# A change to a kernel

A Trainium2 kernel in raw Bass. Each change is traced through the code before it is run; then its result is given, and at the end why.

## The inputs

The reference program's inputs, by name, type and shape:

~~~text
x: float32 [64, 32, 256]
cond_2048: float32 [64, 256]
L0_cond_W_ih: float32 [256, 768]
L0_cond_W_hh: float32 [256, 768]
L0_cond_b_ih: float32 [768]
L0_cond_b_hh: float32 [768]
L0_attn_Wq: float32 [2048, 256]
L0_attn_Wk: float32 [2048, 256]
L0_attn_Wv: float32 [2048, 256]
L0_attn_Wo: float32 [256, 2048]
L0_attn_gq: float32 [128]
L0_attn_gk: float32 [128]
L0_cond2_b: float32 [256]
L0_ffn_w_gate: float32 [1024, 256]
L0_ffn_w_up: float32 [1024, 256]
L0_ffn_w_down: float32 [256, 1024]
L0_ffn_ln_weight: float32 [1024]
L1_cond_W_emb: float32 [256, 512]
L1_cond_b_emb: float32 [512]
L1_cond_g_norm: float32 [256]
L1_cond_W_qkv: float32 [256, 768]
L1_cond_g_q: float32 [16]
L1_cond_g_k: float32 [16]
L1_cond_W_out: float32 [256, 256]
L1_attn_gamma: float32 [256]
L1_attn_Wq: float32 [256, 2048]
L1_attn_Wkv: float32 [256, 256]
L1_attn_Wo: float32 [2048, 256]
L1_ffn_w_fc: float32 [1024, 256]
L1_ffn_w_proj: float32 [256, 1024]
~~~

## The kernel

This version passes the check below. Parts that the changes do not touch are left out, as marked.

~~~python
from contextlib import ExitStack
import numpy as np
import concourse.bass as bass
from concourse import mybir
F32 = mybir.dt.float32
BF16 = mybir.dt.bfloat16
I32 = mybir.dt.int32
ALU = mybir.AluOpType
ACT = mybir.ActivationFunctionType
AX = mybir.AxisListType
P = 128
B, T, D = 64, 32, 256
KD = D // P
H, HD = 16, 128
CD = 16
F = 1024
KF = F // P
GB = P // T
NA = 8
HALF = 2
BA = B // NA
TA = BA * T
GA = TA // P
# ... lines 24 to 51 left out
        self.sem, self.per_trip, self.n = sem, per_trip, 0
# ... lines 53 to 61 left out
def layers(nc, io, out):
    with ExitStack() as ctx:
# ... lines 64 to 82 left out
        w_big = sb("w_big", [P, 4, KD * H * HD])
        gru_mem = sb("gru_mem", [P, 2 * H * TA])
# ... lines 85 to 88 left out
        x1_late = w_big[:, 2, 3328:3840].rearrange("p (g n) -> p g n", g=GA)
        x2 = w_big[:, 2, 2048:2560].rearrange("p (g n) -> p g n", g=GA)
# ... lines 91 to 93 left out
        down_q = ffn_mem[:, 2 * F:3 * F].bitcast(BF16).rearrange("p (k n) -> p k n", k=KF)
        ln_row = ffn_mem[:, 3 * F:4 * F]
        fc_t = ffn_mem[:, 0:2 * F].rearrange("p (k n) -> p k n", k=KD)
        proj_t = ffn_mem[:, 2 * F:4 * F].rearrange("p (k n) -> p k n", k=KF)
# ... lines 98 to 102 left out
        psum = ctx.enter_context(nc.psum_tensor("psum", [P, 8, 512], F32))
        def bank(b):
            return psum[:, b, :]
# ... lines 106 to 113 left out
        def carve(area, n):
            o = carve_at[0]
            carve_at[0] += n
            return area[:, o:o + n]
# ... lines 118 to 132 left out
        w5_tmp = [area.rearrange("p (j n) -> p j n", j=GROUP) for area in
# ... lines 134 to 136 left out
        late = W5_PARTS[-1][0]
        rest = work[:, 0:RC]
        rest_abs = work[:, 12800:12800 + RC]
        rest_tmp = [w_big[:, 2, u * GROUP * RC:(u + 1) * GROUP * RC].rearrange("p (j n) -> p j n", j=GROUP) for u in range(2)]
# ... lines 141 to 144 left out
        def w5_piece(q):
            return gru_mem[:, (q - late) * PC:(q - late + 1) * PC] if q >= late else w5[:, q * PC:(q + 1) * PC]
# ... lines 147 to 160 left out
        head_ss = work[:, 9216:9216 + TA]
        p_rows = work[:, 9728:10240]
        att_t = work[:, 10240:10752].rearrange("p (e i) -> p e i", i=T)
        o_t = gru_mem[:, 0:H * TA].rearrange("p (h n) -> p h n", h=H)
# ... lines 165 to 174 left out
        def hidden_bufs(area):
            return (area[:, 0:1024], area[:, 1024:2048], area[:, 2048:2560].bitcast(BF16),
                    area[:, 2560:3072].bitcast(BF16).rearrange("p (f n) -> p f n", f=KF), area[:, 3072:4096])
        hid_of = [hidden_bufs(gru_mem[:, 4096:8192]), hidden_bufs(w_big[:, 3, :])]
        y_max, y_scale, gate_a, up_a = (stats[:, 320 + 4 * j:320 + 4 * j + GA] for j in range(4))
        h_ss, h_ms, h_r, h_max, h_rc, h_f, *h_as = (stats[:, 336 + j:337 + j] for j in range(6 + GA))
        w_all = w_big[:, :, :].rearrange("p w n -> p (w n)")
# ... lines 182 to 206 left out
        NC = GA * 2 * H
        c_ms, c_r, c_tmp = (stats[:, 8 + NC * j:8 + NC * (j + 1)] for j in range(3))
        c_max, c_sum, r_max, r_sum = (stats[:, 208 + 16 * j:224 + 16 * j] for j in range(4))
        l_bn = stats[:, 272:272 + 6 * GA].rearrange("p (g n) -> p g n", g=GA)
        l_mean, l_var, l_d, l_ms, l_r, l_b = (stats[:, 288 + GA * j:288 + GA * (j + 1)] for j in range(6))
        xl = work[:, 8704:9216].rearrange("p (g n) -> p g n", g=GA)
        xl_t = work[:, 9216:9728].rearrange("p (k n) -> p k n", k=KD)
        k_rot = work[:, 9728:10240].rearrange("p (s n) -> p s n", s=2)
        mask_bf = sb("mask_bf", [P, T], BF16)
        p1_t = work[:, 10496:11520].rearrange("p (g n) -> p g n", g=GA)
        r_att = work[:, 11520:12544].rearrange("p (g e j) -> p g e j", g=GA, j=T)
        q_cos = gru_mem[:, 0:4096].rearrange("p (h n) -> p h n", h=H)
        q_sin = gru_mem[:, 4096:8192].rearrange("p (h n) -> p h n", h=H)
        w5_back = [h_all.rearrange("p k b t -> p (k b t)")[:, n * 512:(n + 1) * 512] for n in range(7)] + [w_emb[:, 512:1024]]
        x3_buf = work[:, 12544:13056].rearrange("p (g n) -> p g n", g=GA)
# ... lines 222 to 228 stand in the diff
            (sem(n) for n in ("const_in", "gru_in", "steps_in", "emb_in", "raw_in", "w5_in", "wqk_in", "wv_in", "wo_in", "x_in",
                                      "x2_out", "v_in"))
        v_out = [sem(f"v_out{j}") for j in range(2)]
        v_sum, v_kept = tally("v_sum", 0), tally("v_kept", 0)
        const_on = tally("const_on", 0)
        raw_sum_on, raw_sum_all, prep_step = tally("raw_sum_on", 0), tally("raw_sum_all", 0), tally("prep_step", 0)
        ternary_on = tally("ternary_on", 0)
        shr_top = tally("shr_top", NG)
        shr_pre, shr_raised, shr_cut, rest_on, sq_on, w5_based, w5_on, shr_err, in_step, out_step = \
            (tally(n, k) for n, k in (("shr_pre", 1), ("shr_raised", NG), ("shr_cut", NG), ("rest_on", NG), ("sq_on", NG),
                                      ("w5_based", 1), ("w5_on", 1), ("shr_err", NG), ("in_step", 4), ("out_step", 10)))
        rest_based, rest_set, rest_sq, rest_sum, rest_done = \
            (tally(n, 0) for n in ("rest_based", "rest_set", "rest_sq", "rest_sum", "rest_done"))
        w5_turned, w5_kept = tally("w5_turned", 0), tally("w5_kept", 0)
        bias_in, hid_in, rows_in = sem("bias_in"), sem("hid_in"), sem("rows_in")
# ... lines 244 to 265 left out
        wa_in, wb_in, w_out_in, xc_in, xr_in, y_out = (sem(n) for n in ("wa_in", "wb_in", "w_out_in", "xc_in", "xr_in", "y_out"))
# ... lines 267 to 280 left out
                ("o1_on", BA), ("wo1_sum", GA), ("x3_on", GA)))
        x3_turned, xt2_on, conv2_on, fc_sum, relu_on, h2_on, res_on, pj_sum, y_on = \
            (tally(n, k) for n, k in (
                ("x3_turned", 1), ("xt2_on", 1), ("conv2_on", 2 * T), ("fc_sum", KF), ("relu_on", KF), ("h2_on", KF),
                ("res_on", 1), ("pj_sum", 1), ("y_on", 1)))
        c_step, r_step = tally("c_step", 26), tally("r_step", 11)
        block = ctx.enter_context(nc.Block())
        def x1_of(c):
            return x1 if c % 2 else x1_late
        def hid_bufs(c):
            return hid_of[isinstance(c, int) and c == NA - 1]
        def o1_of(c):
            return o1_first if isinstance(c, int) and c == 0 else o1_t
        def rows_of(c):
            return first_rows if isinstance(c, int) and c == 0 else x_c
# ... lines 296 to 302 stand in the diff
            return 2 if isinstance(c, int) and c == 0 else 4
        def cqk_bank(c, g):
            return 3 - g if isinstance(c, int) and c == 0 else 5
        def cv_out(c, g):
            return bank(2 if isinstance(c, int) and c == 0 else 4)[:, g * D:(g + 1) * D]
        def pj_out(c, g):
            return bank(6 + g)[:, 0:D] if isinstance(c, int) and c == NA - 1 else bank(6)[:, g * D:(g + 1) * D]
        def own_squares(c):
            return isinstance(c, int) and c >= NA - 2
        def co_bank(c):
            return 2 if isinstance(c, int) and c == 0 else 6
        def cw_bank(c):
            return 5 if isinstance(c, int) and c == 0 else 7
        def wo1_bank(g):
            return 3 if g else 5
# ... lines 318 to 323 left out
        def _(sp):
# ... lines 325 to 335 left out
            sp.dma_start(w_big[:, 2, :], io["Wv"]).then_inc(wv_in, 16)
            for j, src in enumerate(("Wq", "Wk")):
                sp.dma_start(w_big[:, j, :], io[src]).then_inc(wqk_in, 16)
            sp.dma_start(w_big[:, 3, :], io["Wo"]).then_inc(wo_in, 16)
# ... lines 340 to 345 left out
            def store_w5(n):
# ... lines 347 to 350 left out
                sp.dma_start(w5_dram[:, begin * PC:end * PC], gru_mem[:, 0:(end - begin) * PC] if begin == late else
# ... lines 352 to 355 left out
            with sp.Fori(0, 10) as pair:
                store_values(pair)
            store_w5(0)
            with sp.Fori(0, 4) as before:
# ... lines 360 to 378 left out
            def chunk(i, tail, ffn):
                if tail:
                    store_x2(i - 2)
                if ffn:
# ... lines 383 to 413 left out
            with sp.Fori(0, NA - 3) as last:
                chunk(last + 2, True, True)
            last_chunk(NA - 1)
            sp.wait_ge(x2_on.sem, GA * NA)
            sp.dma_start(out[:, GA * (NA - 1):GA * NA, :], x2).then_inc(y_out, 16)
            sp.wait_ge(y_out, 16)
# ... lines 420 to 426 left out
            def store(c):
                sp.wait_ge(y_on.sem, c + 1)
                sp.dma_start(out[:, bass.ds(c * GA, GA), :], y_buf).then_inc(y_out, 16)
# ... lines 430 to 432 left out
            with sp.Fori(0, NA - 4) as c:
# ... lines 434 to 441 left out
            for g in range(GA):
                sp.wait_ge(y_on.sem, NA + g)
                sp.dma_start(out[:, GA * (NA - 1) + g:GA * (NA - 1) + g + 1, :], y_buf[:, g:g + 1, :]).then_inc(y_out, 16)
            sp.wait_ge(y_out, (NA + 2) * 16)
        @block.tensor
        def _(pe):
# ... lines 448 to 466 left out
            def value_tile(pair, n, parts=range(KD)):
# ... lines 468 to 472 left out
                for k in parts:
                    for j in range(2):
                        mm = pe.matmul(bank(4 + n)[j * B:(j + 1) * B, :], h_all[:, k, :, 2 * pair + j],
                                       w_big[:, 2, k * H * HD + n * 512:k * H * HD + (n + 1) * 512],
# ... lines 477 to 508 left out
            def qk_tiles(i, u, tiles):
                for n in tiles:
# ... lines 511 to 513 left out
                    for o in range(HP):
                        at = (u * HU + pair * HP + o) * HD
                        for k in range(KD):
                            mm = pe.matmul(bank(n % 2)[:, o * TA:(o + 1) * TA],
                                           w_big[:, s, k * H * HD + at:k * H * HD + at + HD],
# ... lines 519 to 521 left out
            def square_sums(unit, pair):
# ... lines 523 to 525 left out
                for s in range(2):
                    for o in range(HP):
                        r = slice((2 * s + o) * T, (2 * s + o + 1) * T)
                        mm = pe.matmul(bank(2)[r, 0:TA], picks[:, PAIRS - 1 - pair:PAIRS - 1 - pair + T],
                                       sq[:, pair % 2 * 2 + s, o * TA:(o + 1) * TA],
                                       start=(pair == 0), stop=(pair == PAIRS - 1))
                mm.then_inc(pick_sum.sem, 1)
            def turn_squares(unit):
                pe.wait_ge(ss_kept.sem, unit + 1)
                for g in range(GA):
                    mm = pe.transpose(bank(2)[:, TA + g * P:TA + (g + 1) * P], head_ss[:, g * P:(g + 1) * P], ident[:])
# ... lines 537 to 570 left out
            def down_turn(c, g):
# ... lines 572 to 576 left out
                for f in range(KF):
                    mm = pe.transpose(bank_bf(6)[:, f * P:(f + 1) * P], hid_q[:, f * P:(f + 1) * P], ident_bf[:])
                mm.then_inc(hq_turned.sem, 1)
            def down(c, g):
# ... lines 581 to 585 left out
                for f in range(KF):
                    mm = pe.matmul(bank(7)[:, 0:D], hq_t[:, f, :], down_q[:, f, :], start=(f == 0), stop=(f == KF - 1))
                mm.then_inc(down_sum.sem, 1)
            def turn_x1(c):
                pe.wait_ge(x1_on.sem, GA * c + GA)
                for k in range(KD):
                    for g in range(GA):
                        mm = pe.transpose(bank(3)[:, k * TA + g * P:k * TA + (g + 1) * P],
# ... lines 594 to 602 left out
            def turn_yq(c):
                pe.wait_ge(yq_on.sem, c + 1)
                for k in range(KD):
                    for g in range(GA):
                        mm = pe.transpose(bank_bf(7)[:, k * TA + g * P:k * TA + (g + 1) * P],
                                          yq[:, g * D + k * P:g * D + (k + 1) * P], ident_bf[:])
                mm.then_inc(yq_turned.sem, 1)
            def residual(c, groups, heads=range(H)):
                for g in groups:
                    for h in heads:
                        mm = pe.matmul(wo_out(c, g), o_t[:, h, g * P:(g + 1) * P],
                                       w_big[:, 3, h * D:(h + 1) * D], start=(h == 0), stop=(h == H - 1))
                    if heads[-1] == H - 1:
                        mm.then_inc(wo_sum.sem, 1)
            def chunk(i):
                c = i - 1
                first, tail, ffn = i == 0, i >= 2, i >= 1
# ... lines 620 to 628 left out
                if ffn:
# ... lines 630 to 638 left out
                if ffn:
# ... lines 640 to 647 left out
                if ffn:
# ... lines 649 to 676 left out
                if ffn:
# ... lines 678 to 683 left out
                if ffn:
# ... lines 685 to 764 left out
            def turn_w5(tiles):
                for n in tiles:
# ... lines 767 to 814 left out
            def q_heads(c, heads):
                for h in heads:
                    if h == 2:
                        pe.wait_ge(v1_on.sem, c + 1)
                    elif h == 3:
                        pe.wait_ge(kr_on.sem, c + 1)
                    elif h >= 4:
                        pe.wait_ge(q_on.sem, H * c + h - 3)
                    for k in range(KD):
                        mm = pe.matmul(bank((h + 2) % 4)[:, 0:TA], wq1[:, k, h * HD:(h + 1) * HD], xl_t[:, k, :],
                                       start=(k == 0), stop=(k == KD - 1))
                    mm.then_inc(qh_sum.sem, 1)
# ... lines 827 to 835 left out
                                       k_rot[:, s, tok], q[:, :, tok], start=False, stop=(s == 1))
                mm.then_inc(sc_sum.sem, 1)
            def rot_outputs(c, g):
                pe.wait_ge(p1_on.sem, GA * c + g + 1)
                for b in range(GB):
                    n = g * GB + b
                    if n >= 4:
                        pe.wait_ge(o1_on.sem, BA * c + n - 3)
                    rows = slice(b * T, (b + 1) * T)
                    pe.matmul(bank((2 + n) % 4), v1[rows, g, :], p1_t[rows, g, :], start=True, stop=True)\
                        .then_inc(pv1_sum.sem, 1)
            def rot_project(c, g, heads):
                pe.wait_ge(o1_on.sem, BA * c + (BA if g else GB))
                for h in heads:
                    mm = pe.matmul(bank(wo1_bank(g))[:, 0:D], o1_of(c)[:, h, g * P:(g + 1) * P], wo1[:, h, :],
# ... lines 851 to 862 stand in the diff
                for k in range(KD):
                    for g in range(GA):
                        mm = pe.transpose(dst[:, k * TA + g * P:k * TA + (g + 1) * P], src[:, g, k * P:(k + 1) * P], ident[:])
                return mm
            def turn_x3(c):
                pe.wait_ge(x3_on.sem, GA * c + GA)
                channels_first(bank(7), ffn1(c)[0]).then_inc(x3_turned.sem, 1)
            def turn_rows(c):
                pe.wait_ge(xn_on.sem, c + 1)
                if not (isinstance(c, int) and c == 0):
                    pe.wait_ge(cz_on.sem, GA * c)
                channels_first(bank(row_bank(c)), xn).then_inc(xn_turned.sem, 1)
            def pj(c, groups):
                if 0 in groups:
                    pe.wait_ge(h2_on.sem, KF * c + KF)
                for g in groups:
                    for f in range(KF):
                        mm = pe.matmul(pj_out(c, g), h2_t[:, f, g * P:(g + 1) * P], proj_t[:, f, :],
                                       start=(f == 0), stop=(f == KF - 1))
                    if isinstance(c, int) and c == NA - 1:
                        mm.then_inc(pj_sum.sem, 1)
                if GA - 1 in groups and not (isinstance(c, int) and c == NA - 1):
                    mm.then_inc(pj_sum.sem, 1)
            def chunk1(i, cond, rot, ffn, prep, late):
                ci, ni = i + 1, i - 1
                begun = isinstance(i, int) and i == 0
                e = NA - 1
# ... lines 890 to 897 stand in the diff
                    pe.wait_ge(xnt_on.sem, ci + 1)
                    cond_qk(ci, 0)
                if ffn and rot:
                    turn_x3(ni)
                if rot:
                    pe.wait_ge(xlt_on.sem, i + 1)
                    for j in range(2):
                        for k in range(KD):
                            mm = pe.matmul(bank(1)[:, j * TA:(j + 1) * TA], w_kv[:, k, j * HD:(j + 1) * HD], xl_t[:, k, :],
                                           start=(k == 0), stop=(k == KD - 1))
                    mm.then_inc(kv_sum.sem, 1)
                if begun:
                    turn_y(e)
                if cond:
                    pe.wait_ge(cqkv_kept.sem, 3 * ci + 1)
                    cond_qk(ci, 1)
                if rot:
                    for g in range(GA):
                        for k in range(KD):
                            mm = pe.matmul(bank(0)[:, g * HD:(g + 1) * HD], xl_t[:, k, g * P:(g + 1) * P],
                                           w_kv[:, k, 2 * HD:3 * HD], start=(k == 0), stop=(k == KD - 1))
                    mm.then_inc(kv_sum.sem, 1)
                    q_heads(i, range(0, 2))
                if cond:
                    cond_v(ci)
                if begun:
                    q_heads(i, range(2, 4))
                    turn_yq(e)
                    q_heads(i, range(4, 6))
                    pe.wait_ge(yqt_on.sem, e + 1)
                    gate_up(e, 0)
                    q_heads(i, range(6, 9))
# ... lines 930 to 936 stand in the diff
                if begun:
                    gate_up(e, 2)
                    q_heads(i, range(10, 13))
                    gate_up(e, 3)
                    cond_scores(ci, 0)
                    cond_turn(ci, 1)
                    q_heads(i, range(13, H))
                    down_turn(e, 0)
                    rot_scores(i, 0)
                    rot_scores(i, 1)
                    down(e, 0)
                    cond_scores(ci, 1)
                    rot_outputs(i, 0)
                    down_turn(e, 1)
                    down(e, 1)
                    rot_outputs(i, 1)
                    rot_project(i, 0, range(0, 8))
                    pe.wait_ge(x2_on.sem, NA * GA)
                else:
                    if rot:
                        q_heads(i, range(10, 15))
                    if cond:
                        cond_scores(ci, 0)
                    if rot:
                        q_heads(i, (15,))
                    if cond:
                        cond_turn(ci, 1)
                    if rot:
# ... lines 965 to 968 left out
                    if late:
                        pj(ni - 1, (0,))
                    if rot:
                        rot_outputs(i, 0)
                    if late:
                        pj(ni - 1, (1,))
                    if rot:
                        rot_outputs(i, 1)
                        rot_project(i, 0, range(0, 8))
                if cond:
                    if late:
                        pe.wait_ge(y_on.sem, ni)
                    cond_outputs(ci, 0)
                if rot:
                    rot_project(i, 0, range(8, H))
                if cond:
                    cond_project(ci, 0)
                    if rot:
                        rot_project(i, 1, range(0, 5))
                    cond_outputs(ci, 1)
# ... lines 989 to 1000 stand in the diff
                    turn_w5(range(PIECES))
# ... lines 1002 to 1008 stand in the diff
            pe.wait_ge(wqk_in, 16 * 2)
            pe.wait_ge(h_kept.sem, T)
            pe.wait_ge(const_on.sem, 10)
            for n in range(QK_TILES):
                qk_tiles(0, 0, (n,))
                if n % 2 == 0 and n:
                    square_sums(0, n // 2 - 1)
            for n in range(0, 2):
                value_tile(T // 2 - 1, n)
            square_sums(0, 3)
            for n in range(2, V_TILES):
                value_tile(T // 2 - 1, n)
            pe.wait_ge(v_kept.sem, V_TILES * T // 2 - 2)
            pe.wait_ge(wo_in, 16)
            for i in range(NA - 1):
                chunk(i)
            last_chunk(NA - 1)
# ... lines 1026 to 1033 stand in the diff
        @block.scalar
        def _(act):
            for dst, src in ((w_hh, "W_hh"), (taps, "condT")):
                act.dma_start(dst, io[src]).then_inc(hid_in, 16)
            for dst, src in ((h_rows[:, 0, :], "cond_rows"), (ident[:], "ident")):
                act.dma_start(dst, io[src]).then_inc(rows_in, 16)
            act.wait_ge(const_on.sem, 7)
            act.activation(stats[:, 444:445], magic_col[:], ACT.Tanh)
            def keep_values(pair, half):
                for n in (2 * half, 2 * half + 1):
                    act.wait_ge(v_sum.sem, V_TILES * pair + n + 1)
                    if pair or half:
                        act.wait_ge(v_out[n % 2], 32 * (2 * pair + half))
                    act.activation(v_stage[:, n % 2, :], bank(4 + n), ACT.Copy).then_inc(v_kept.sem, 1)
            def absolute(q):
# ... lines 1049 to 1063 left out
            def from_top(n):
                upper = w5_tmp[n % NG][:, HALF:GROUP, :]
                act.wait_ge(shr_raised.sem, n + 1)
                act.activation(upper, upper, ACT.Relu, bias=top_col[:], scale=-1.0).then_inc(shr_top.sem, 1)
# ... lines 1068 to 1101 left out
            def keep_qk(unit, tiles):
                for n in tiles:
# ... lines 1104 to 1127 left out
            def keep_sums(unit):
                act.wait_ge(pick_sum.sem, unit * PAIRS + PAIRS)
                act.activation(head_ss, bank(2)[:, 0:TA], ACT.Identity, bias=head_eps[:]).then_inc(ss_kept.sem, 1)
            def keep_means(unit):
# ... lines 1132 to 1134 left out
                act.activation(qk_ms.rearrange("p (n h o) -> p n o h", n=2 * GA, o=HP),
                               bank(2)[:, TA:2 * TA].rearrange("p (n o x) -> p n o x", n=2 * GA, o=HP)[:, :, :, 0:PAIRS],
# ... lines 1137 to 1160 left out
            def keep_outputs(unit, u, tiles):
                for n in tiles:
# ... lines 1163 to 1190 left out
            def keep_yq(c):
                act.wait_ge(yq_turned.sem, c + 1)
                act.activation(yq_t.rearrange("p k n -> p (k n)"), bank_bf(7)[:, 0:KD * TA], ACT.Copy)\
                    .then_inc(yqt_on.sem, 1)
            def chunk(i):
                c = i - 1
                first, tail, ffn = i == 0, i >= 2, i >= 1
# ... lines 1198 to 1207 left out
                elif ffn:
# ... lines 1209 to 1223 left out
                if ffn:
# ... lines 1225 to 1248 left out
                if ffn:
# ... lines 1250 to 1256 left out
                if ffn:
                    keep_yq(c)
            def last_chunk(i):
# ... lines 1260 to 1282 left out
                row_squares(0)
# ... lines 1284 to 1314 left out
                row_squares(1)
# ... lines 1316 to 1321 left out
            def keep_w5(tiles):
                for n in tiles:
                    act.wait_ge(w5_turned.sem, n + 1)
                    src = bank(n % 2).rearrange("p (j n) -> p j n", j=4)
                    if n < 4:
                        dst = fc_t[:, :, 2 * n * P:(2 * n + 2) * P].rearrange("p k (o n) -> p o k n", o=2)
# ... lines 1328 to 1332 left out
            def row_squares(c):
                act.wait_ge(xc_in, 16 * c + 16)
                for g in range(GA):
                    if not (isinstance(c, int) and c == 0 and g == 0):
                        act.wait_ge(xs_on.sem, GA * c + g)
                    act.activation(square_junk, rows_of(c)[:, g, :], ACT.Square, scale=float(D ** -0.5),
                                   accum_out=x_ms[:, g:g + 1]).then_inc(xs_on.sem, 1)
# ... lines 1340 to 1394 left out
                    act.wait_ge(wo1_sum.sem, GA * c)
                for n in range(g * GB, (g + 1) * GB):
                    act.wait_ge(pv1_sum.sem, BA * c + n + 1)
                    act.activation(o1_of(c)[:, :, n * T:(n + 1) * T], bank((2 + n) % 4).rearrange("p (h i) -> p h i", h=H),
                                   ACT.Copy).then_inc(o1_on.sem, 1)
            def keep_x3(c):
                act.wait_ge(x3_turned.sem, c + 1)
                act.activation(ffn1(c)[1].rearrange("p k n -> p (k n)"), bank(7), ACT.Copy).then_inc(xt2_on.sem, 1)
            def keep_residual(c):
                act.wait_ge(y_out, 16 * c + 16)
                act.activation(y_buf.rearrange("p g n -> p (g n)"), x3_buf.rearrange("p g n -> p (g n)"),
                               ACT.Copy).then_inc(res_on.sem, 1)
            def relus(c, tiles):
                for f in tiles:
# ... lines 1409 to 1415 stand in the diff
            def chunk1(i, cond, rot, ffn, prep, late):
                ci, ni = i + 1, i - 1
                begun = isinstance(i, int) and i == 0
                e = NA - 1
                if rot:
                    act.wait_ge(xl_turned.sem, i + 1)
                    for k in range(KD):
                        ins = act.activation(xl_t[:, k, :], bank(0)[:, k * TA:(k + 1) * TA], ACT.Copy,
                                             scale=cols[:, GM0 + k:GM0 + k + 1])
                    ins.then_inc(xlt_on.sem, 1)
                if cond:
                    keep_cond_qk(ci, 0, 1)
                if ffn and rot:
                    keep_x3(ni)
                if begun:
                    keep_y(e)
                if cond:
                    keep_cond_qk(ci, 1, 2)
                if rot:
                    act.wait_ge(kv_sum.sem, 2 * i + 2)
# ... lines 1436 to 1441 stand in the diff
                    silu(e, 1)
                    hidden_squares(e, 0)
                if cond:
                    keep_cond_turned(ci, 0)
                if begun:
                    silu(e, 2)
                    silu(e, 3)
                    hidden_squares(e, 1)
                if cond:
                    keep_cond_turned(ci, 1)
                if begun:
                    keep_hidden(e, 0)
                if rot:
                    rot_exps(i, 0)
                    rot_exps(i, 1)
                if begun:
                    keep_hidden(e, 1)
                if cond:
                    cond_exps(ci, 0)
                if rot:
                    keep_rot_outputs(i, 0)
                if cond:
                    spread_cond_probs(ci, 0)
                if rot:
                    keep_rot_outputs(i, 1)
                if cond:
# ... lines 1468 to 1490 stand in the diff
                    keep_residual(ni)
            keep_qk(0, range(0, 2))
            squares(GROUPS - 2)
            keep_qk(0, range(2, 4))
            squares(GROUPS - 1)
            keep_qk(0, range(4, QK_TILES))
            act.wait_ge(raw_in, 16 * 3)
            sum_raw(0)
            keep_values(T // 2 - 1, 0)
            act.wait_ge(shr_err.sem, GROUPS)
            keep_sums(0)
            sum_raw(1)
            keep_values(T // 2 - 1, 1)
            sum_raw(2)
            for i in range(NA - 1):
                chunk(i)
# ... lines 1507 to 1514 stand in the diff
        @block.gpsimd
        def _(pool):
            const_on.raised_by(pool.memset(ones[:], 1.0))
            const_on.raised_by(pool.memset(minus_half[:], -0.5))
            const_on.raised_by(pool.memset(magic_col[:], MAGIC))
            const_on.raised_by(pool.memset(top_col[:], MAGIC + QMAX))
            const_on.raised_by(pool.memset(less_col[:], -float(QMAX)))
            const_on.raised_by(pool.memset(rms_eps[:], 1e-6))
            const_on.raised_by(pool.memset(head_eps[:], 1e-5))
            const_on.raised_by(pool.memset(picks[:], 0.0))
            pool.wait_ge(const_on.sem, 8)
            const_on.raised_by(pool.memset(picks[:, PAIRS - 1:PAIRS], 1.0 / HD))
            def times_base(q):
                pool.wait_ge(in_step.sem, in_step.at(q + 1, 0))
# ... lines 1529 to 1536 left out
            for q in range(3, PIECES):
                times_scale(q - 3)
                if q >= late:
                    pool.wait_ge(hid_sum.sem, (q - late + 1) * PC // B + 1)
# ... lines 1541 to 1554 left out
            def chunk(i, tail, ffn):
# ... lines 1556 to 1565 left out
                for g in range(GA):
                    pool.wait_ge(cqkv_kept.sem, 3 * c + g + 1)
                    pool.tensor_tensor(c_sq[:, g, :], c_qk[:, g, :], c_qk[:, g, :], ALU.mult).then_inc(csq_on.sem, 1)
            def norm_rms(c):
                pool.wait_ge(lv_on.sem, c + 1)
                pool.tensor_tensor(l_r, l_ms, minus_half[:, 0:GA], ALU.pow).then_inc(lr_on.sem, 1)
                pool.wait_ge(lr_on.sem, c + 1)
                pool.tensor_tensor(l_b, l_mean, l_r, ALU.mult).then_inc(lb_on.sem, 1)
            def relu_squares(c, tiles):
                for f in (() if own_squares(c) else tiles):
                    pool.wait_ge(relu_on.sem, KF * c + f + 1)
                    pool.tensor_tensor(h2_t[:, f, :], relu[:, f % 2, :], relu[:, f % 2, :], ALU.mult).then_inc(h2_on.sem, 1)
            def chunk1(i, cond, rot, ffn, prep, late):
                if cond:
                    cond_squares(i + 1)
# ... lines 1581 to 1596 stand in the diff
            times_scale(PIECES - 1)
            chunk(0, False, False)
            chunk(1, False, True)
            pool.wait_ge(rest_set.sem, NG + 1)
            rest_done.raised_by(pool.tensor_tensor(blocks(rest), blocks(rest), per_block(rest_scale), ALU.mult))
            with pool.Fori(0, NA - 3) as last:
                chunk(last + 2, True, True)
            head_rms(UNITS - 2)
            hidden_rms(NA - 3, 0)
            hidden_rms(NA - 3, 1)
            row_rms(0)
            cond_squares(0)
            pool.wait_ge(pv_sum.sem, UNITS * PAIRS)
            pads_on.raised_by(pool.memset(c_v, 0.0))
            hidden_rms(NA - 2, 0)
            hidden_rms(NA - 2, 1)
            row_rms(1)
# ... lines 1614 to 1621 stand in the diff
        @block.vector
        def _(dve):
            def link(ins, step=prep_step, trip=0, fill=None):
                step.raised_by(ins)
                if fill is not None:
                    next(fill, None)
                dve.wait_ge(step.sem, step.at(trip, step.n))
            def conv(c, lags, x, y, in_on, halves, conv_on, bias):
                for lag in lags:
                    for k in range(KD):
                        tap = taps[:, k, B - 1 - lag:B - lag]
                        src = x[:, k, :].rearrange("p (b t) -> p b t", t=T)
                        dst = y[:, k, :].rearrange("p (b t) -> p b t", t=T)
                        if lag == 0:
                            if k < halves:
# ... lines 1637 to 1910 left out
            def chunk(i):
                c = i - 1
                first, tail, ffn = i == 0, i >= 2, i >= 1
# ... lines 1914 to 1917 left out
                def conv1(lags):
                    if ffn:
                        conv(c, lags, x_t, y_t, xt_on, 1, conv_on, cols[:, B0:B0 + KD])
# ... lines 1921 to 1937 left out
                if ffn:
# ... lines 1939 to 1958 left out
                if ffn:
                    quantise_y(c, flink)
                    ffn_step.end_trip()
            def last_chunk(i):
# ... lines 1963 to 1972 left out
                def conv1(lags):
                    conv(c, lags, x_t, y_t, xt_on, 1, conv_on, cols[:, B0:B0 + KD])
# ... lines 1975 to 2029 left out
            def conv_last(lags):
                conv(NA - 1, lags, x_t, y_t, xt_on, 1, conv_on, cols[:, B0:B0 + KD])
# ... lines 2032 to 2035 left out
            def film_rows(c, clink):
# ... lines 2037 to 2039 left out
                for j, op in ((0, ALU.mult), (1, ALU.add)):
                    for k in range(KD):
                        src = bank(row_bank(c))[:, k * TA:(k + 1) * TA] if j == 0 else xn_t[:, k, :]
# ... lines 2043 to 2081 left out
            def turn_k(c, rlink):
                dve.wait_ge(kv_sum.sem, 2 * c + 1)
                for j, tabs in enumerate(((cos_k, sin_k2), (sin_k, cos_k2))):
                    for s in range(2):
                        ins = dve.tensor_tensor(by_sequence((k_rot, k_tmp)[j][:, s, :]),
                                                by_sequence(bank(1)[:, j * TA:(j + 1) * TA]),
# ... lines 2088 to 2091 left out
            def turn_q(c, heads):
                for h in heads:
                    dve.wait_ge(qh_sum.sem, H * c + h + 1)
                    src = by_sequence(bank((h + 2) % 4)[:, 0:TA])
# ... lines 2096 to 2110 left out
                rlink(dve.tensor_reduce(r_sum, att1, AX.X, ALU.add))
                rlink(dve.reciprocal(r_sum, r_sum))
                rlink(dve.tensor_tensor(att1, att1, per_row(r_sum, T), ALU.mult))
                dve.transpose(p1_t[:, g, :], att1.rearrange("p e j -> p (e j)")).then_inc(p1_on.sem, 1)
            def add_attention1(c):
                dve.wait_ge(xr_in, 16 * c + 16)
                for g in range(GA):
                    dve.wait_ge(wo1_sum.sem, GA * c + g + 1)
                    dve.tensor_tensor(ffn1(c)[0][:, g, :], bank(wo1_bank(g))[:, 0:D], x_r[:, g, :], ALU.add)\
                        .then_inc(x3_on.sem, 1)
            def chunk1(i, cond, rot, ffn, prep, late):
                ci, ni = i + 1, i - 1
                def clink(ins):
                    link(ins, c_step, ci)
                def rlink(ins):
# ... lines 2126 to 2131 stand in the diff
                e = NA - 1
                def elink(ins):
                    link(ins, hid_step, e)
                def turn_heads(n):
                    for _ in range(2 * n):
                        next(heads, None)
                conv2(range(0, 3))
                if rot:
                    turn_k(i, rlink)
                if begun:
                    quantise_y(e, lambda ins: link(ins, ffn_step, e))
                    ffn_step.end_trip()
                if rot:
                    turn_heads(1)
                if cond:
# ... lines 2147 to 2150 left out
                if begun:
# ... lines 2152 to 2154 left out
                conv2(range(3, 4))
                if begun:
# ... lines 2157 to 2159 left out
                if begun:
# ... lines 2161 to 2163 left out
                conv2(range(4, 7))
                if rot:
# ... lines 2166 to 2168 left out
                if begun:
# ... lines 2170 to 2174 left out
                if rot:
                    rot_soft_out(i, 1, rlink)
                if cond:
                    cond_soft_out(ci, 0, clink)
                if begun:
                    add_ffn(e, 1)
                if rot and not cond:
                    conv2(range(7, T))
                if late:
                    dve.wait_ge(res_on.sem, ni)
                    dve.wait_ge(pj_sum.sem, ni)
                    dve.tensor_tensor(y_buf.rearrange("p g n -> p (g n)"), bank(6),
                                      y_buf.rearrange("p g n -> p (g n)"), ALU.add).then_inc(y_on.sem, 1)
                if cond:
                    cond_soft_in(ci, 1, clink)
                if cond:
                    conv2(range(7, 10))
# ... lines 2192 to 2203 stand in the diff
                if ffn and not cond:
                    dve.wait_ge(y_out, 16 * ni + 16)
                    if rot:
                        dve.wait_ge(pj_sum.sem, ni + 1)
                        dve.tensor_tensor(y_buf.rearrange("p g n -> p (g n)"), bank(6),
                                          ffn1(ni)[0].rearrange("p g n -> p (g n)"), ALU.add).then_inc(y_on.sem, 1)
                    else:
                        for g in range(GA):
                            dve.wait_ge(pj_sum.sem, ni + g + 1)
                            dve.tensor_tensor(y_buf[:, g, :], pj_out(ni, g), ffn1(ni)[0][:, g, :],
                                              ALU.add).then_inc(y_on.sem, 1)
                if rot and cond:
                    if ffn:
                        dve.wait_ge(res_on.sem, ni + 1)
                    add_attention1(i)
                if rot:
                    r_step.end_trip()
            for part in range(2, 5):
                piece_out(PIECES - 2, part)
            errors(GROUPS - 2)
            errors(GROUPS - 1)
            for part in range(5):
                piece_out(PIECES - 1, part)
            rest_group(0)
            rest_group(1)
            for i in range(NA - 1):
                chunk(i)
# ... lines 2231 to 2238 stand in the diff
def trig_tables():
    inv = (1.0 / np.float32(10000.0) ** (np.arange(0, HD, 2, dtype=np.float32) / np.float32(HD))).astype(np.float32)
    angle = np.concatenate([inv, inv])[:, None] * np.arange(T, dtype=np.float32)[None, :]
    cos, sin = np.cos(angle).astype(np.float32), np.sin(angle).astype(np.float32)
    sign = np.where(np.arange(HD) < HD // 2, -1.0, 1.0).astype(np.float32)[:, None]
    scale = np.float32(HD ** -0.5)
    mask = np.where(np.arange(T)[None, :] > (np.arange(P) % T)[:, None], np.float32(NEG), np.float32(0))
    return np.ascontiguousarray(np.stack(
        [mask, cos, sin, cos * scale, sin * sign * scale, -cos * sign * scale, sin * scale], 1).astype(np.float32))
def host_layouts(inp):
    a = {k: np.asarray(v) for k, v in inp.items()}
    x, cond = a["x"], a["cond_2048"]
    def rows(w):
        return np.ascontiguousarray(w.reshape(-1, P, w.shape[1]).transpose(1, 0, 2))
    def flat(w):
# ... lines 2254 to 2308 left out
~~~

## The check

Each version is built for the chip and then run in the instruction-level simulator with its race detector on. The run must end, and the outputs must be finite and agree with the reference within bounds. A version can fail by a data race, a semaphore race, a deadlock, NaN or inf, wrong values, a read of memory that it has not written, or a refusal by the build. The simulator fills memory that was never written with NaN and refuses most reads of bytes that still belong to an earlier tile.

## Change 1, to the kernel above

~~~diff
--- before.py
+++ after.py
@@ -222,7 +222,7 @@
         h2_t = h_all[:, 0].rearrange("p b t -> p (b t)").rearrange("p (f n) -> p f n", f=KF)
         states = h_all[:, 1].rearrange("p b t -> p (b t)")
         x3_t = states[:, 0:512].rearrange("p (k n) -> p k n", k=KD)
-        y3_t = states[:, 512:1024].rearrange("p (k n) -> p k n", k=KD)
+        y3_homes = [area.rearrange("p (k n) -> p k n", k=KD) for area in (states[:, 512:1024], w_big[:, 2, 2048:2560])]
         relu = states[:, 1024:1536].rearrange("p (u n) -> p u n", u=2)
         k_tmp = states[:, 1536:2048].rearrange("p (s n) -> p s n", s=2)
         const_in, gru_in, steps_in, emb_in, raw_in, w5_in, wqk_in, wv_in, wo_in, x_in, x2_out, v_in = \
@@ -296,7 +296,9 @@
         def ffn1(c):
             if isinstance(c, int) and c == NA - 1:
                 return x_c, *(work[:, j * 512:(j + 1) * 512].rearrange("p (k n) -> p k n", k=KD) for j in range(2))
-            return x3_buf, x3_t, y3_t
+            return x3_buf, x3_t, y3_homes[c % 2]
+        def fc_out(c, f):
+            return bank(f % 2)[:, 0:TA] if c >= NA - 2 else bank(6)[:, f % 2 * TA:(f % 2 + 1) * TA]
         def wo_out(c, g):
             return bank(g)[:, 0:D] if isinstance(c, int) and c == NA - 1 else bank(3)[:, g * D:(g + 1) * D]
         def row_bank(c):
@@ -851,12 +853,14 @@
                                    start=(h == 0), stop=(h == H - 1), skip_group_check=True)
                 if heads[-1] == H - 1:
                     mm.then_inc(wo1_sum.sem, 1)
-            def fc(c):
-                for f in range(KF):
+            def fc(c, tiles=range(KF)):
+                if 0 in tiles:
+                    pe.wait_ge(conv2_on.sem, 2 * T * c + 2 * T)
+                for f in tiles:
                     if f >= 2:
                         pe.wait_ge(relu_on.sem, KF * c + f - 1)
                     for k in range(KD):
-                        mm = pe.matmul(bank(f % 2)[:, 0:TA], fc_t[:, k, f * P:(f + 1) * P], ffn1(c)[2][:, k, :],
+                        mm = pe.matmul(fc_out(c, f), fc_t[:, k, f * P:(f + 1) * P], ffn1(c)[2][:, k, :],
                                        start=(k == 0), stop=(k == KD - 1))
                     mm.then_inc(fc_sum.sem, 1)
             def channels_first(dst, src):
@@ -890,8 +894,6 @@
                 if isinstance(i, int) and i == 1:
                     pe.wait_ge(w5_kept.sem, PIECES)
                 if rot:
-                    if late:
-                        pe.wait_ge(relu_on.sem, KF * ni)
                     pe.wait_ge(xl_on.sem, i + 1)
                     channels_first(bank(0), xl).then_inc(xl_turned.sem, 1)
                 if cond:
@@ -930,7 +932,10 @@
                     gate_up(e, 1)
                     q_heads(i, range(9, 10))
                 elif rot:
-                    q_heads(i, range(2, 10))
+                    for h in range(2, 10, 2):
+                        q_heads(i, range(h, h + 2))
+                        if late:
+                            fc(ni - 1, range(h - 2, h))
                 if cond:
                     pe.wait_ge(cqkv_kept.sem, 3 * ci + 3)
                     cond_turn(ci, 0)
@@ -989,12 +994,13 @@
                     if rot:
                         rot_project(i, 1, range(5, 10))
                     cond_project(ci, 1)
+                    if rot and not begun:
+                        rot_project(i, 1, range(10, 13))
                 elif rot:
                     rot_project(i, 1, range(H))
                 if rot and not cond:
                     turn_x3(i)
-                if ffn:
-                    pe.wait_ge(conv2_on.sem, 2 * T * ni + 2 * T)
+                if ffn and ni >= NA - 2:
                     fc(ni)
                 if begun:
                     pe.wait_ge(w5_again, 16 * PIECES)
@@ -1002,7 +1008,7 @@
                 if prep:
                     turn_rows(i + 2)
                 if rot and cond:
-                    rot_project(i, 1, range(10, H))
+                    rot_project(i, 1, range(10 if begun else 13, H))
                 if ffn and not cond:
                     pe.wait_ge(y_on.sem, ni)
                     pj(ni, range(GA))
@@ -1026,8 +1032,8 @@
             pe.wait_ge(wb_in, 16 * 2)
             chunk1(0, True, True, False, True, False)
             chunk1(1, True, True, True, True, False)
-            with pe.Fori(0, NA - 4) as last:
-                chunk1(last + 2, True, True, True, True, True)
+            for i in range(2, NA - 2):
+                chunk1(i, True, True, True, True, True)
             chunk1(NA - 2, True, True, True, False, True)
             chunk1(NA - 1, False, True, True, False, True)
             chunk1(NA, False, False, True, False, False)
@@ -1409,7 +1415,7 @@
                     act.wait_ge(fc_sum.sem, KF * c + f + 1)
                     if f >= 2:
                         act.wait_ge(h2_on.sem, KF * c + f - 1)
-                    act.activation(relu[:, f % 2, :], bank(f % 2)[:, 0:TA], ACT.Relu).then_inc(relu_on.sem, 1)
+                    act.activation(relu[:, f % 2, :], fc_out(c, f), ACT.Relu).then_inc(relu_on.sem, 1)
                     if own_squares(c):
                         act.wait_ge(relu_on.sem, KF * c + f + 1)
                         act.activation(h2_t[:, f, :], relu[:, f % 2, :], ACT.Square).then_inc(h2_on.sem, 1)
@@ -1436,6 +1442,8 @@
                     act.activation(v1[:].rearrange("p g n -> p (g n)"), bank(0)[:, 0:GA * HD], ACT.Copy).then_inc(v1_on.sem, 1)
                 if cond:
                     keep_cond_v(ci)
+                if late:
+                    relus(ni - 1, range(KF))
                 if begun:
                     keep_yq(e)
                     silu(e, 0)
@@ -1468,23 +1476,21 @@
                     cond_exps(ci, 1)
                     keep_cond_outputs(ci, 0)
                     spread_cond_probs(ci, 1)
+                if prep and not begun:
+                    row_squares(i + 2)
+                if cond:
                     keep_cond_outputs(ci, 1)
                 if rot and not cond:
                     keep_x3(i)
-                if ffn:
-                    relus(ni, range(0, 2))
-                if prep:
+                if ffn and ni >= NA - 2:
+                    relus(ni, range(KF))
+                if begun:
                     row_squares(i + 2)
-                if begun:
                     keep_w5(range(0, 4))
-                if ffn:
-                    relus(ni, range(2, 4))
                 if prep:
                     scale_rows(i + 2)
                 if begun:
                     keep_w5(range(4, PIECES))
-                if ffn:
-                    relus(ni, range(4, KF))
                 if cond:
                     apply_norm(ci)
                 if ffn and cond:
@@ -1507,8 +1513,8 @@
             last_chunk(NA - 1)
             chunk1(0, True, True, False, True, False)
             chunk1(1, True, True, True, True, False)
-            with act.Fori(0, NA - 4) as last:
-                chunk1(last + 2, True, True, True, True, True)
+            for i in range(2, NA - 2):
+                chunk1(i, True, True, True, True, True)
             chunk1(NA - 2, True, True, True, False, True)
             chunk1(NA - 1, False, True, True, False, True)
             chunk1(NA, False, False, True, False, False)
@@ -1581,16 +1587,12 @@
                 if isinstance(i, int) and i == 0:
                     hidden_rms(NA - 1, 0)
                     hidden_rms(NA - 1, 1)
-                if ffn:
-                    relu_squares(i - 1, range(0, 2))
+                if late:
+                    relu_squares(i - 2, range(KF))
                 if prep:
                     row_rms(i + 2)
-                if ffn:
-                    relu_squares(i - 1, range(2, 4))
                 if cond:
                     norm_rms(i + 1)
-                if ffn:
-                    relu_squares(i - 1, range(4, KF))
             pool.wait_ge(rest_on.sem, GROUPS)
             pool.wait_ge(h_on.sem, T)
             pool.memset(probs_t[:], 0.0).then_inc(pads_on.sem, 1)
@@ -1614,8 +1616,8 @@
             norm_rms(0)
             chunk1(0, True, True, False, True, False)
             chunk1(1, True, True, True, True, False)
-            with pool.Fori(0, NA - 4) as last:
-                chunk1(last + 2, True, True, True, True, True)
+            for i in range(2, NA - 2):
+                chunk1(i, True, True, True, True, True)
             chunk1(NA - 2, True, True, True, False, True)
             chunk1(NA - 1, False, True, True, False, True)
             chunk1(NA, False, False, True, False, False)
@@ -2126,6 +2128,10 @@
                     link(ins, r_step, i)
                 def conv2(lags):
                     if ffn and rot:
+                        if 0 in lags and ni == 1:
+                            dve.wait_ge(y_out, 16)
+                        if 0 in lags and ni >= 2:
+                            dve.wait_ge(fc_sum.sem, KF * (ni - 1))
                         conv(ni, lags, *ffn1(ni)[1:], xt2_on, 1, conv2_on, None)
                 heads = turn_q(i, range(H)) if rot else iter(())
                 begun = isinstance(i, int) and i == 0
@@ -2192,12 +2198,16 @@
                 if cond:
                     cond_soft_out(ci, 1, clink)
                 if cond:
-                    conv2(range(10, T))
+                    conv2(range(10, 20))
                 if cond:
                     layer_norm(ci, clink)
                     c_step.end_trip()
+                if cond:
+                    conv2(range(20, 26))
                 if prep:
                     film_rows(i + 2, lambda ins: link(ins, c_step, i + 2))
+                if cond:
+                    conv2(range(26, T))
                 if rot and not cond:
                     add_attention1(i)
                     conv(i, range(T), *ffn1(i)[1:], xt2_on, 1, conv2_on, None)
@@ -2231,8 +2241,8 @@
             last_chunk(NA - 1)
             chunk1(0, True, True, False, True, False)
             chunk1(1, True, True, True, True, False)
-            with dve.Fori(0, NA - 4) as last:
-                chunk1(last + 2, True, True, True, True, True)
+            for i in range(2, NA - 2):
+                chunk1(i, True, True, True, True, True)
             chunk1(NA - 2, True, True, True, False, True)
             chunk1(NA - 1, False, True, True, False, True)
             chunk1(NA, False, False, True, False, False)
~~~

### Trace

1. The hunks in order.
- `y3_t` becomes `y3_homes`: home 0 is `states[:, 512:1024]`, home 1 is `w_big[:, 2, 2048:2560]`.
- `ffn1(c)` picks `y3_homes[c % 2]`. New `fc_out`: whole banks 0/1 for c >= 6, the two 256-column halves of bank 6 for c < 6.
- PE `fc` takes a tile list, waits for `conv2_on` itself and writes `fc_out`.
- PE `chunk1` drops `relu_on` >= KF*ni before bank 0.
- PE runs `fc(ni - 1, ...)` two tiles at a time among `q_heads`.
- PE `rot_project(i, 1, ...)` is split at 13, and the tail `fc(ni)` is kept only for ni >= 6.
- Fori loops are unrolled on PE, ACT, Pool and DVE.
- ACT `relus` reads `fc_out`, runs after `keep_cond_v` for `late`, and at the tail for ni >= 6. `row_squares` moves earlier when `prep and not begun`.
- Pool squares relus of chunk i-2.
- DVE `conv2` gains `y_out` / `fc_sum` waits, and its lags are split at 10, 20, 26, T.

2. Coverage of fc. Trips 2..7 have `late`, which gives fc(0)..fc(5). Trip 7 has ni = 6 and adds fc(6); trip 8 has ni = 7 and runs fc(7). The order on PE is 0..7, so `fc_sum` values KF*c+f+1 remain in order. ACT does relus 0..5 late, then 6 and 7 at the tail. Pool handles `relu_squares(i - 2)` for 0..5, and `own_squares` covers 6 and 7. Counts agree.

3. Are the y3 homes safe? Trip 3: `conv2` writes chunk 2 into home 0 after `dve.wait_ge(fc_sum.sem, KF * (ni - 1))` = 8, so fc(0) has finished reading it. PE meanwhile reads home 1 for fc(1). Trip 7 (ni = 6) waits for 40, which is fc(4) done. Home 1 is the address of `x2`. The first write is at ni = 1, behind `dve.wait_ge(y_out, 16)`; `sp.dma_start(out[:, GA * (NA - 1):GA * NA, :], x2).then_inc(y_out, 16)` is the first increment printed, and 16 is its full count. Other uses of that part of `w_big` lie in omitted lines; nothing printed collides. `c % 2` requires integers, and the unrolled loops supply them.

4. Does `relu` or `h2_t` lose an ordering? In trip 3, fc(1) follows `pj(0, ...)` of trip 2 on PE, and `pj` had waited for `h2_on` >= 8, so both relu slots had been squared. ACT writes a new relu only after fc_sum 9, a matmul behind the pj reads; matmuls complete in program order by the Trainium skill's TensorE page. Within a chunk, tile f waits for `h2_on` >= KF*c+f-1. This closes.

5. Bank 0 without the removed wait. It guarded ACT's read of fc tiles in banks 0/1 against `channels_first(bank(0), xl)` of the next trip. For c < 6 fc no longer writes these banks. fc(6) writes them in trip 7, and trip 8 has no `rot`. fc(6)'s own start follows `rot_project(i, 1, ...)`, which waits for `o1_on` BA*c+BA, so the attention outputs have been read. Closed.

6. Bank 6 at its outer edges. `co_bank` is 6, and `cond_outputs(ci, 1)` of the previous trip was the last writer; its keeper's signal to `cond_project` is in omitted lines. `pj(ni - 1, (0,))` begins after `h2_on` is complete, hence after all eight relu reads. DVE's read of bank 6 follows `pj_sum`, and `cond_outputs` waits for `y_on` >= ni. These edges show no fault.

7. Bank 6 inside one fc pair. Could PE write while ACT reads it? Trip 2, c = 0, after heads 2 and 3: `fc(0, range(0, 2))`.
- f = 0: two matmuls into `bank(6)[:, 0:256]`, then `fc_sum` = 1.
- f = 1: `if f >= 2` is false, so there is no wait; two matmuls go straight to `bank(6)[:, 256:512]`, then `fc_sum` = 2.
ACT: `act.wait_ge(fc_sum.sem, KF * c + f + 1)` with f = 0 passes at 1, and `act.activation(relu[:, f % 2, :], fc_out(c, f), ACT.Relu)` reads `bank(6)[:, 0:256]`, all 128 partitions. Nothing orders this read with the f = 1 matmuls. The bytes are disjoint, but the bank and all four quadrants are the same.

8. Might ACT always be late enough? ACT reaches `relus(ni - 1, range(KF))` just after `keep_cond_v(ci)`, whose matmuls precede q_heads 2 and 3. PE still has two heads and all of fc tile 0 to do, and head 3 may wait for `kr_on`. So ACT will normally be parked on `fc_sum` and start its read as PE begins tile 1. Whatever the timing, no semaphore orders them.

9. Do later tiles wait? Tile 2 waits for `relu_on` >= 1, the release of its own half only. Tile 3 waits for `relu_on` >= 2, while ACT may be reading tile 2 in the other half; the same holds for 5 against 4 and 7 against 6. Even tile 2 may meet the read of tile 1. The wait distance of two tiles was right when `bank(f % 2)` gave alternating banks; now both buffers are in one bank.

10. Is that a fault? The Trainium skill's PSUM page says TensorE writing and ScalarE reading one bank × quadrant at once raise PSUM_COLLISION even at disjoint columns, and that guards must go by bank × quadrant, not by address. The printed code elsewhere follows this: `pj` with both groups in bank 6 increments only after the last group, and for c = NA-1, where each group signals, `pj_out` gives `bank(6 + g)`. `wo1_bank(g)` likewise uses banks 5 and 3. The accumulation bits are no trouble: each k pair finishes before the next start clears the bank.

11. Deadlock? ACT now stays in relus until tile 7, which PE issues after heads 8 and 9. These need `q_on` up to H*c+6 from DVE. Pool's `relu_squares(i - 2)` comes after `cond_squares(i + 1)`, fed by `cqkv_kept`, which ACT has already raised. `cond_turn(ci, 0)` is issued after tile 7, so ACT's later `keep_cond_turned` is not needed earlier by PE. Some DVE lines are omitted; no cycle is visible.

12. Remaining moves. `row_squares(i + 2)` waits for `xc_in`, whose load is in omitted lines. `film_rows` follows `conv2(range(20, 26))`, and the last lags precede the next trip's fc, guarded by `conv2_on` >= 64*c+64. `rot_project` covers heads 10..12 then 13..15 in its own bank 3, or 10..15 when begun. No fault is found here.

13. Weighing. The homes, counts and slot reuse hold. The one fault is the pair of fc halves in bank 6: from trip 2, tile 1's matmul is unordered with ACT's relu of tile 0. The forecast is a data race in its PSUM bank conflict form, met first at chunk 0's fc; finite values at disjoint columns would otherwise come out right.

Verdict before the run: it fails with a data race (chance of passing: 12 in 100).

### Result

The version failed with a data race.

~~~text
PsumBankConflict: PSUM bank conflict (core 0): Activation READ(psum) and the earlier PE WRITE(psum) both use PSUM bank 6, partitions 0-31, and nothing orders them: the earlier instruction is PE instruction #3141 and engine Activation is only synchronized with PE instructions through #3139.
Prior Instruction I-4400 :  PE Matmult out=[dt.float32@psum_set+3328:[[4096, 128], [1, 256]]] in=[dt.float32@h_all_set+2816:[[4096, 128], [1, 256]], dt.float32@ffn_mem_set+1152:[[4096, 128], [1, 128]]] start_tensor_calc=False stop_tensor_calc=True tile_size=(128, 128) tile_position=(0, 0)  update:S[fc_sum]++1
Current Instruction I-8563 : ACT Activation wait:S[fc_sum]>=1 out=[dt.float32@h_all_set+3072:[[4096, 128], [1, 256]]] in=[dt.float32@psum_set+3072:[[4096, 128], [1, 256]], 0, 1, 0] func=ActivationFunctionType.Relu  update:S[relu_on]++1
~~~

## Trying a fix

Step 7 found this fault: PE's tile 1 write `psum_set+3328`, instruction #3141, meets ACT's tile 0 read `psum_set+3072` in bank 6. ACT's wait `fc_sum` >= 1 covers PE only through #3139. Step 9's later pairs share it. A bank 6 tile must wait for the preceding tile's relu.

~~~diff
--- before.py
+++ after.py
@@ -858,6 +858,7 @@
                     pe.wait_ge(conv2_on.sem, 2 * T * c + 2 * T)
                 for f in tiles:
-                    if f >= 2:
-                        pe.wait_ge(relu_on.sem, KF * c + f - 1)
+                    held = 2 if c >= NA - 2 else 1
+                    if f >= held:
+                        pe.wait_ge(relu_on.sem, KF * c + f + 1 - held)
                     for k in range(KD):
                         mm = pe.matmul(fc_out(c, f), fc_t[:, k, f * P:(f + 1) * P], ffn1(c)[2][:, k, :],
~~~

For c < 6, tile f now waits for `relu_on` >= KF*c+f, so ACT has left bank 6 before PE writes again; chunks 6 and 7 keep the distance of two. Counts are unchanged. ACT's relu of the preceding tile needs only finished matmuls and earlier Pool squares, so no cycle appears. The risk is a second conflict in left-out lines: other users of bank 6 or of the second y3 home. A pass is likelier than not. Chance of passing: 77 in 100.

The patched version passed the check.

The run confirms that waiting for the preceding tile's relu removes the bank 6 conflict; the patched version was not run on a chip. The patch cures the fault and keeps the rest of the change. It gives up the overlap, for c < 6, of one tile's matmuls with the preceding tile's relu. `fc_out` is another place to mend, but left-out lines decide which bank is free. "needs only" leaves out ACT's earlier queue, such as `keep_cond_v(ci)`. "tile f now waits" holds from f = 1 on: tile 0 has no wait for `relu_on`, and its order after earlier users of bank 6 rests on the edges of step 6, partly in left-out lines.

## Why change 1 failed

The deciding rule is in the Trainium skill's PSUM page: accesses by two engines are guarded by bank × quadrant, so disjoint columns do not separate them. Before the change `bank(f % 2)` gave adjacent tiles separate banks, so a wait two tiles back was enough.

A chip would be harmed if the accesses overlap: by that page TensorE writing against a ScalarE read raises `PSUM_COLLISION`, and colliding reads mostly return wrong data.

The trace in hindsight. Steps 7 and 9 decided it, and step 10 gave the right rule. Step 1 is false in "whole banks 0/1 for c >= 6": `[:, 0:TA]` takes 256 of the 512 columns of each; nothing later rests on it. Steps 3, 6, 11 and 12 left doubts on left-out lines (other uses of home 1, the keeper of `cond_outputs`, DVE order, the `xc_in` load). The patched version keeps all of these, so in the simulator they did not fail. Step 8's timing is a likelihood, not shown by the message.

To carry over. When double-buffered PSUM tiles move from two banks into column halves of one, on the same quadrants, check that each TensorE write is ordered with the other half's reader, not only with its own.
